# A change to a kernel

A Trainium2 kernel in raw Bass. Each change is traced through the code before it is run; then its result is given, and at the end why.

## The inputs

From the reference program:

~~~python
kernel_name = 'mk_macaron_d1_jaxref_r4_4761e6'
_drawn_inputs = setup_inputs
def setup_inputs(seed: int=0):
    np.random.seed(seed)
    _w = jnp.asarray
    def _L0_attn_setup():
        import jax, jax.numpy as jnp
        import numpy as np
        H = 256
        B_SZ = 4
        L = 512
        key = jax.random.key(seed)
        ks = jax.random.split(key, 7)
        s_in = 1.0 / np.sqrt(H)
        x = jax.random.normal(ks[0], (B_SZ, L, H), dtype=jnp.float32)
        W_proj = jax.random.uniform(ks[1], (4 * H, H), minval=-s_in, maxval=s_in, dtype=jnp.float32)
        W_delta = jax.random.uniform(ks[2], (H, H), minval=-s_in, maxval=s_in, dtype=jnp.float32)
        b_delta = jax.random.uniform(ks[3], (H,), minval=-s_in, maxval=s_in, dtype=jnp.float32)
        A = 0.02 * jax.random.normal(ks[4], (1, 1, H), dtype=jnp.float32)
        Bp = 0.02 * jax.random.normal(ks[5], (1, H, 1), dtype=jnp.float32)
        D = jnp.ones((1,), dtype=jnp.float32)
        return {'x': x, 'W_proj': W_proj, 'A': A, 'Bp': Bp, 'D': D, 'W_delta': W_delta, 'b_delta': b_delta}
    _L0_attn_in = _L0_attn_setup()
    def _L0_ffn_setup():
        import math
        import jax, jax.numpy as jnp
        import numpy as np
        CAPACITY_FACTOR = 1.25
        key = jax.random.key(seed)
        ks = jax.random.split(key, 5)
        B, S, H, F, E = (4, 1024, 256, 256, 32)
        scale_in = 1.0 / math.sqrt(H)
        scale_mid = 1.0 / math.sqrt(F)
        return {'x': jax.random.normal(ks[0], (B, S, H), dtype=jnp.float32), 'w_router': jax.random.normal(ks[1], (H, E), dtype=jnp.float32) * scale_in, 'w_gate': jax.random.normal(ks[2], (E, H, F), dtype=jnp.float32) * scale_in, 'w_up': jax.random.normal(ks[3], (E, H, F), dtype=jnp.float32) * scale_in, 'w_down': jax.random.normal(ks[4], (E, F, H), dtype=jnp.float32) * scale_mid}
    _L0_ffn_in = _L0_ffn_setup()
    _d = {'L0_attn_x': _L0_attn_in['x'], 'L0_attn_W_proj': _L0_attn_in['W_proj'], 'L0_attn_A': _L0_attn_in['A'], 'L0_attn_Bp': _L0_attn_in['Bp'], 'L0_attn_D': _L0_attn_in['D'], 'L0_attn_W_delta': _L0_attn_in['W_delta'], 'L0_attn_b_delta': _L0_attn_in['b_delta'], 'L0_ffn_w_router': _L0_ffn_in['w_router'], 'L0_ffn_w_gate': _L0_ffn_in['w_gate'], 'L0_ffn_w_up': _L0_ffn_in['w_up'], 'L0_ffn_w_down': _L0_ffn_in['w_down']}
    _x0 = _d['L0_attn_x']
    _d['L0_attn_x'] = jax.random.normal(jax.random.fold_in(jax.random.key(seed), 1), (8, 2048, 256), dtype=_x0.dtype)
    del _x0
    return _d
def setup_inputs(seed=0):
    import zlib
    import numpy as np
    out = dict(_drawn_inputs(seed))
    spreads = {}
    factors = {}
    for name, (base, spread) in spreads.items():
        noise = np.random.default_rng([zlib.crc32(name.encode()), seed]).standard_normal(out[name].shape)
        drawn = base * np.exp(spread * noise) if base else spread * noise
        out[name] = jnp.asarray(drawn.astype(out[name].dtype))
    for name, factor in factors.items():
        out[name] = (out[name] * factor).astype(out[name].dtype)
    return out
~~~

## The kernel

This version passes the check below. Parts that the changes do not touch are left out, as marked.

~~~python
from contextlib import ExitStack
import concourse.bass as bass
from concourse import mybir
ALU = mybir.AluOpType
ACT = mybir.ActivationFunctionType
AX = mybir.AxisListType.X
F32 = mybir.dt.float32
F32R = mybir.dt.float32r
BF16 = mybir.dt.bfloat16
U32 = mybir.dt.uint32
P = 128
H = 256
HC = H // P
E = 32
F = 256
BATCH, SEQ = 8, 2048
T = BATCH * SEQ
NT = T // P
TB = SEQ // P
CAP = -(-5 * T // (4 * E))
ET = CAP // P
DROP = E * CAP
CH = 2
NC = TB // CH
NU = BATCH * NC
CT = CH * P
EPS = 1e-5
SL = CAP // 2
assert CAP % P == 0 and SL >= 256 and SL <= 512
R_ID, R_A, R_B, R_G = H, H + 1, H + 2, H + 3
# ... lines 31 to 36 stand in the diff
    eng.sem_inc(PASSED[eng.engine], 1)
class Count:
    def __init__(self, sem, credit=0):
        self.sem, self.credit = sem, credit
    def at(self, n):
        assert n + self.credit >= 1
        return n + self.credit
    def grant(self, eng):
        eng.sem_inc(self.sem, self.credit)
class Links:
    def __init__(self, sem):
        self.sem, self.n = sem, 0
    def next(self):
        self.n += 1
        return self.n
def macaron(nc, x, w_proj0, w_delta_t, w_c, w_c_t, w_r_t, a_vec, b_vec, d_vec, b_delta,
            w_router, w_gate, w_up, w_down, c_f32, c_bf16, c_u32, out):
    with ExitStack() as ctx:
        names = [0]
        def sb(shape, dt=F32, stack=ctx, name="t"):
            names[0] += 1
            return stack.enter_context(nc.sbuf_tensor(f"{name}_{names[0]}", shape, dt))
        def sem(name):
            names[0] += 1
            return ctx.enter_context(nc.semaphore(f"{name}_{names[0]}"))
        def count(name, credit=0):
            return Count(sem(name), credit)
# ... lines 64 to 75 stand in the diff
        EMPTY = sb([P, E, ET], U32, name="empty")
        FR = 10
# ... lines 78 to 90 stand in the diff
            return ap.unsqueeze(2).to_broadcast([P, ap.shape[1], k])
        class Stream:
            X = sb([P, XR, TB, H], F32, name="x")
            SLOTS = 4 * XR
            loaded = [sem(f"x_in{k}") for k in range(4 * XR)]
            stored = [sem(f"x_out{k}") for k in range(4 * XR)]
# ... lines 97 to 103 left out
            def tile(self, k):
                return self.X[:, (k + 4 * self.first) // TB % XR, k % TB, :]
            def quarter(self, q):
                return self.X[:, (q + self.first) // 4 % XR, 4 * (q % 4):4 * (q % 4) + 4, :]
            def load(self, sp, q):
                use, slot = divmod(q + self.first, self.SLOTS)
                if use:
                    sp.wait_ge(self.stored[slot], 16 * use)
                sp.dma_start(self.quarter(q), self.src[q]).then_inc(self.loaded[slot], 16)
            def arrived(self, eng, q):
                use, slot = divmod(q + self.first, self.SLOTS)
                eng.wait_ge(self.loaded[slot], 16 * (use + 1))
            def store(self, sp, q, based):
                sp.wait_ge(based.sem, based.at(2 * q + 2))
                sp.dma_start(self.dst[q], self.quarter(q)).then_inc(self.stored[(q + self.first) % self.SLOTS], 16)
# ... lines 119 to 121 left out
        class Tail:
            def __init__(self, stack, tag, turn_banks, logit_banks, count_bank, groups, stream, slots):
# ... lines 124 to 127 left out
                gt = CH * max(hi - lo for lo, hi in groups)
# ... lines 129 to 153 left out
                self.ohd = count(f"{tag}_onehot")
                self.cnt = count(f"{tag}_count")
                self.cread = count(f"{tag}_count_read")
# ... lines 157 to 163 stand in the diff
                self.shifted.grant(dve)
                self.ready.grant(dve)
                dve.memset(self.carry[:], 0.0).then_inc(self.carried.sem, 1)
            def dve_stats(self, dve, n):
                lo = self.groups[self.group_of[n]][0]
                for j in range(CH):
                    ins = dve.bn_stats(self.bs[:, self.group_of[n] % 2, CH * (n - lo) + j, :],
                                       self.stream.tile(CH * n + j))
# ... lines 172 to 182 left out
            def pool_rstd(self, pool, g):
# ... lines 184 to 186 left out
                if lo % NC == 0:
                    pool.wait_ge(self.ready.sem, self.ready.at(t - 1))
# ... lines 189 to 192 left out
                links = self.pool_links
# ... lines 194 to 209 left out
            def pool_base(self, pool, n):
                t = n // NC
                pool.wait_ge(self.normed.sem, self.normed.at(n + 1))
                pool.wait_ge(self.scaled.sem, self.scaled.at(self.group_of[n] + 1))
                apart(pool)
                for j in range(CH):
                    k = CH * n % TB + j
                    x_t = self.stream.tile(CH * n + j)
                    ins = nc.gpsimd.tensor_scalar(x_t, x_t, self.s1[:, t % 2, k:k + 1], self.s2[:, t % 2, k:k + 1],
                                                  ALU.mult, ALU.add)
                ins.then_inc(self.based.sem, 1)
            def pool_scatter(self, pool, t, tiles):
                pool.wait_ge(self.ready.sem, self.ready.at(t + 1))
                apart(pool)
                for k in tiles:
                    nc.gpsimd.indirect_dma_start(
                        out=self.slots, out_offset=bass.IndirectOffsetOnAxis(ap=self.slot[:, t % XR, k:k + 1], axis=0),
                        in_=self.xn[:, t % XR, k, :], in_offset=None, bounds_check=DROP - 1, oob_is_err=False,
                    ).then_inc(self.scattered[t % XR], 16)
            def all_scattered(self, pool):
                for k in range(XR):
                    pool.wait_ge(self.scattered[k], 16 * TB * len(range(k, BATCH, XR)))
            def act_setup(self, act):
                self.evac.grant(act)
                self.normed.grant(act)
# ... lines 235 to 241 stand in the diff
                    k = CH * n % TB + j
                    ins = act.activation(self.xn[:, t % XR, k, 0:H], self.stream.tile(CH * n + j), ACT.Identity,
                                         bias=self.nb[:, t % 2, k:k + 1], scale=self.rb[:, t % 2, k:k + 1])
                ins.then_inc(self.normed.sem, 1)
            def act_evac(self, act, n):
                act.wait_ge(self.turned.sem, self.turned.at(n + 1))
# ... lines 248 to 264 stand in the diff
            def pe_setup(self, pe):
                self.logits.grant(pe)
            def pe_turn(self, pe, n):
                pe.wait_ge(self.normed.sem, self.normed.at(n + 1))
# ... lines 269 to 274 left out
                ins.then_inc(self.turned.sem, 1)
# ... lines 276 to 286 left out
            def pe_count(self, pe, t):
# ... lines 288 to 291 left out
                ct = ps[:, self.bc, :].rearrange("p (t e) -> p t e", e=E)
                pe.matmul(ct, ONES, mid(self.carry[:], TB), start=True, stop=False, skip_group_check=True)
                for j in range(TB - 1):
                    pe.matmul(ct[:, j + 1:, :], ONES, mid(self.oh[:, j, :], TB - 1 - j), start=False, stop=False,
# ... lines 296 to 301 stand in the diff
                pe.matmul(ps[:, self.bc, 0:E], ONES, self.carry[:], start=True, stop=True).then_inc(self.total, 1)
            def dve_empty(self, dve):
                links = self.post_links
                free = self.cand[:].rearrange("p t e -> p (t e)")[:, 0:E * ET].rearrange("p (e k) -> p e k", k=ET)
                dve.wait_ge(self.total, 1)
                dve.tensor_tensor(free, mid(PLACE, E), last(ps[:, self.bc, 0:E], ET), ALU.is_ge).then_inc(links.sem, 1)
                dve.wait_ge(links.sem, links.next())
                dve.tensor_scalar(free, free, float(BIG), None, ALU.mult).then_inc(links.sem, 1)
                dve.wait_ge(links.sem, links.next())
                dve.tensor_copy(EMPTY[:], free)
            def post(self, dve, t, step):
                links, s = self.post_links, self.small
                lg = ps[:, self.bl[t % len(self.bl)], :].rearrange("p (t e) -> p t e", e=E)
                ct = ps[:, self.bc, :].rearrange("p (t e) -> p t e", e=E)
                mx, rr, se, gt, ci, acc, t1, t2, std = (s[:, k, :] for k in range(9))
                row = self.xn[:, t % XR]
                if step == 0:
                    dve.wait_ge(self.logits.sem, self.logits.at(NC * t + NC))
                    dve.reduce_max(mx, lg, AX).then_inc(links.sem, 1)
                    dve.wait_ge(links.sem, links.next())
                    dve.tensor_tensor(self.d[:], lg, last(mx, E), ALU.subtract).then_inc(self.shifted.sem, 1)
                if step == 1:
                    dve.wait_ge(self.shifted.sem, self.shifted.at(t + 1))
                    dve.scalar_tensor_tensor(self.cand[:], self.d[:], 0.0, mid(REV, TB), ALU.is_ge,
                                             ALU.mult).then_inc(self.chosen.sem, 1)
                    dve.wait_ge(self.chosen.sem, self.chosen.at(t + 1))
                    dve.reduce_max(rr, self.cand[:], AX).then_inc(links.sem, 1)
                    dve.wait_ge(links.sem, links.next())
                    dve.tensor_tensor(self.oh[:], mid(REV, TB), last(rr, E), ALU.is_equal).then_inc(self.ohd.sem, 1)
                if step == 2:
# ... lines 332 to 335 left out
                    dve.reduce_sum(se, self.d[:], AX).then_inc(links.sem, 1)
                    dve.wait_ge(links.sem, links.next())
                    dve.tensor_scalar(row[:, :, R_A], std, 0.5, None, ALU.add)
                    dve.reciprocal(gt, se).then_inc(links.sem, 1)
                    dve.wait_ge(links.sem, links.next())
                if step == 3:
                    dve.wait_ge(self.cnt.sem, self.cnt.at(t + 1))
                    dve.tensor_tensor(self.cand[:], self.oh[:], ct, ALU.mult).then_inc(self.cread.sem, 1)
                    dve.wait_ge(self.cread.sem, self.cread.at(t + 1))
                    dve.reduce_sum(ci, self.cand[:], AX)
                    dve.reduce_sum(self.cr[:], self.oh[:].rearrange("p t e -> p e t"), AX).then_inc(links.sem, 1)
                    dve.wait_ge(links.sem, links.next())
                    dve.tensor_scalar(acc, ci, float(CAP), None, ALU.is_le)
# ... lines 349 to 363 stand in the diff
            with ExitStack() as st:
                stream = Stream(0, x, x1_rows)
                groups = []
# ... lines 367 to 374 stand in the diff
                WIN = sb([P, 6, H], F32, st, "win")
                DV = sb([P, 1], F32, st, "dv")
                WT = sb([P, 2, H], F32, st, "wt")
                block = st.enter_context(nc.Block())
                @block.sync
                def _(sp):
                    sp.dma_start(CF[:], c_f32).then_inc(s_const, 16)
                    for q in range(4):
                        stream.load(sp, q)
                    sp.dma_start(CB[:], c_bf16).then_inc(s_const, 16)
                    sp.dma_start(TOK[:], c_u32).then_inc(s_const, 16)
                    sp.dma_start(WR[:], w_router.rearrange("(a p) e -> p a e", p=P)).then_inc(s_const, 16)
                    for k, w in enumerate((w_proj0, w_delta_t, w_r_t)):
                        sp.dma_start(WIN[:, 2 * k:2 * k + 2, :], w.rearrange("(a p) e -> p a e", p=P)).then_inc(s_w, 16)
# ... lines 389 to 423 stand in the diff
                        if S < NU:
# ... lines 425 to 440 stand in the diff
                                    if n % 2 == 0:
                                        stream.arrived(dve, n // 2)
# ... lines 443 to 448 stand in the diff
                                              ALU.mult).then_inc(s_prepd, 1)
                            dve.wait_ge(s_prepd, 2)
                            dve.tensor_copy(WA[:, 0:2, :], WT[:])
                            dve.tensor_copy(WA[:, 4:6, :], WIN[:, 4:6, :]).then_inc(s_prepd, 1)
                            dve.wait_ge(s_prepd, 3)
                            dve.tensor_tensor(WA[:, 2:4, :], WT[:], WA[:, 0:2, :].bitcast(F32),
# ... lines 455 to 466 stand in the diff
                                for j in range(HC):
                                    ins = pe.matmul(ps[:, 5, kh * H:(kh + 1) * H], WIN[:, j, kh * P:(kh + 1) * P],
                                                    WIN[:, 2 + j, :], start=(j == 0), stop=(j == HC - 1))
                            ins.then_inc(s_prep, 1)
                        for t in batches(S, POST + 2):
                            tail.pe_count(pe, t)
                        if S < NU:
# ... lines 474 to 482 stand in the diff
        whi = count("e_whi")
        wlo = count("e_wlo", 1)
        masked = count("e_id_masked")
        oidx = count("e_oidx")
        based = count("e_base")
        turned = count("e_turned")
# ... lines 489 to 492 left out
        hm = count("e_h", 2)
        hhi = count("e_hhi")
# ... lines 495 to 506 stand in the diff
                HS = sb([P, 2, HC, CAP], F32R, st, "hs")
                YS = sb([P, YR, ET, H], F32, st, "ys")
                ID = sb([P, 2, ET], U32, st, "id")
                OIDX = sb([P, YR, ET], U32, st, "oidx")
                block = st.enter_context(nc.Block())
                widths = [min(2, ET - 2 * q) * P for q in range(NQ)]
                @block.sync
                def _(sp):
                    views = [w.rearrange("e (a p) f -> e p a f", p=P) for w in (w_gate, w_up, w_down)]
                    slot_rows = slots.rearrange("(e k p) d -> e p k d", p=P, k=ET)
                    def weights(e):
                        sp.wait_ge(wlo.sem, wlo.at(3 * e))
                        for k, v in enumerate(views):
                            sp.dma_start(WRAW[:, 2 * k:2 * k + 2, :], v[e % E]).then_inc(w_in, 16)
                    def slots_in(e):
                        if e >= GR:
                            sp.wait_ge(turned.sem, turned.at(NQ * (e - GR + 1)))
# ... lines 524 to 554 stand in the diff
                @block.scalar
                def _(act):
                    def split_w(e, k):
                        if k == 0:
                            act.wait_ge(w_in, e * 48 + 48)
                            act.wait_ge(yd.sem, yd.at(NQ * (e - 1)))
                        act.copy(WS[:, e % 2, 0, 2 * k:2 * k + 2], WRAW[:, 2 * k:2 * k + 2]).then_inc(whi.sem, 1)
                    def x_hi(e, q):
                        act.wait_ge(turned.sem, turned.at(NQ * e + q + 1))
# ... lines 564 to 567 left out
                    def h_hi(e, m):
                        act.wait_ge(hm.sem, hm.at(4 * e + m + 1))
                        if m == 0:
                            act.wait_ge(yd.sem, yd.at(NQ * e))
# ... lines 572 to 578 stand in the diff
                        for k in range(ET):
                            ins = act.activation(YS[:, e % YR, k, :], XG[:, e % GR, k, 0:H], ACT.Identity,
                                                 bias=XG[:, e % GR, k, R_B:R_B + 1], scale=XG[:, e % GR, k, R_A:R_A + 1])
                        ins.then_inc(based.sem, 1)
# ... lines 583 to 607 left out
                def _(dve):
# ... lines 609 to 616 left out
                    def x_lo(e, q):
                        dve.wait_ge(xhi.sem, xhi.at(NQ * e + q + 1))
# ... lines 619 to 622 left out
                    def h_lo(e, m):
                        dve.wait_ge(hhi.sem, hhi.at(4 * e + m + 1))
                        c, f = divmod(m, 2)
                        s = slice(SL * c, SL * c + SL)
# ... lines 627 to 639 stand in the diff
                        dve.wait_ge(yd.sem, yd.at(NQ * e + q + 1))
                        if q == 0:
                            dve.wait_ge(based.sem, based.at(e + 1))
                            apart(dve)
# ... lines 644 to 648 left out
                        ins.then_inc(ysum.sem, 1)
# ... lines 650 to 653 left out
                    for e in range(first, end):
                        more = e + 1 < end
                        for m in range(5):
                            if m < 4:
                                dve.wait_ge(silu.sem, silu.at(4 * e + m + 1))
                                dve.wait_ge(hlo.sem, hlo.at(4 * e + m - 1))
                                dve.tensor_tensor(HF[:, m % 2, :], ps[:, 3 + 2 * (m % 2), 0:SL], SG[:, m % 2, :],
# ... lines 661 to 667 stand in the diff
                            if m >= 1:
                                h_lo(e, m - 1)
                        if more:
# ... lines 671 to 679 left out
                def _(pe):
                    if turn == 0:
                        for c in (gu, yd):
# ... lines 683 to 689 stand in the diff
                                pe.wait_ge(xlo.sem, xlo.at(NQ * e))
                            for j in range(widths[q] // P):
                                for h in range(HC):
                                    o = h * 2 * P + j * P
                                    ins = pe.transpose(ps[:, q % 2, o:o + P],
                                                       XG[:, e % GR, 2 * q + j, h * P:(h + 1) * P], IDENT)
                            ins.then_inc(turned.sem, 1)
# ... lines 697 to 702 left out
                    for e in range(first, end):
# ... lines 704 to 706 left out
                        for m in range(4):
                            c, f = divmod(m, 2)
                            pe.wait_ge(xlo.sem, xlo.at(NQ * e + (2, NQ)[c]))
# ... lines 710 to 719 left out
                        for q in range(NQ):
# ... lines 721 to 723 left out
                            pe.wait_ge(ysum.sem, ysum.at(NQ * e + q - 1))
# ... lines 725 to 731 left out
        def attention():
            with ExitStack() as st:
                BG, BX, BY, BC = 0, 1, 3, 7
# ... lines 735 to 741 stand in the diff
                A1, B1, BD, NBD, ABD = (VEC[:, k, :] for k in range(5))
                RA, NA, VEA, MNA = (s([P, 2, TB]) for _ in range(4))
                BSA, MVA = s([P, 2, 4, 6]), s([P, 2, 4, 2])
                XA = s([P, TB, H + 1])
# ... lines 746 to 757 left out
                normed = count("a_normed", NC + 1)
# ... lines 759 to 781 left out
                def at(S, lag):
                    return [S - lag] if 0 <= S - lag < NU else []
# ... lines 784 to 835 left out
                def _(act):
# ... lines 837 to 842 left out
                    def a_norm(n):
# ... lines 844 to 848 left out
                        for j in range(CH):
                            k = CH * c + j
                            ins = act.activation(XA[:, k, 0:H], stream.tile(CH * n + j), ACT.Identity,
                                                 bias=NA[:, a % 2, k:k + 1], scale=RA[:, a % 2, k:k + 1])
# ... lines 853 to 998 left out
                def _(pe):
# ... lines 1000 to 1002 left out
                    def gram(n):
# ... lines 1004 to 1007 left out
                        for j in range(CH):
                            x_c = XA[:, CH * c + j, :]
                            first = c == 0 and j == 0
                            end = c == NC - 1 and j == CH - 1
                            pe.matmul(ps[:, BG, 0:H + 1], x_c[:, 0:P], x_c, start=first, stop=end,
                                      skip_group_check=True)
                            ins = pe.matmul(ps[:, BG, H + 1:NG], x_c[:, P:H], x_c[:, P:H + 1], start=False, stop=end,
                                            skip_group_check=True)
# ... lines 1016 to 1027 left out
                    def turn(n):
# ... lines 1029 to 1045 left out
                    def residual(n):
# ... lines 1047 to 1052 left out
                        for j in range(CH):
# ... lines 1054 to 1056 left out
                            for i, src in enumerate((YT, CC)):
                                for h in range(HC):
                                    ins = pe.matmul(ps[:, BY, j * H + h * P:j * H + (h + 1) * P],
                                                    src[:, n % 2, h, j * P:(j + 1) * P], DIAG[:, t % 2, i, h, :],
                                                    start=False, stop=(i == 1 and h == HC - 1),
                                                    skip_group_check=True)
                        ins.then_inc(residual_done.sem, 1)
                    for S in range(FIRST, LAST):
# ... lines 1065 to 1078 left out
                        for t in batches(S, COUNT_AT):
                            if t + 2 < BATCH:
                                pe.wait_ge(sums_read.sem, sums_read.at(t + 3))
# ... lines 1082 to 1090 stand in the diff
           L0_ffn_w_router, L0_ffn_w_gate, L0_ffn_w_up, L0_ffn_w_down):
    import concourse.bacc as bacc
    import ml_dtypes
    import numpy as np
    from concourse.bass_utils import run_bass_kernel_spmd
    def c(a):
        return np.ascontiguousarray(a)
    def halves(v):
        return c(np.asarray(v).reshape(HC, P).T)
    w = np.asarray(L0_attn_W_proj)
# ... lines 1101 to 1108 stand in the diff
        x=c(np.asarray(L0_attn_x).reshape(T, H)), w_proj0=c(w[0:H]), w_delta_t=c(np.asarray(L0_attn_W_delta).T),
        w_c=c(w[2 * H:3 * H]), w_c_t=c(w[2 * H:3 * H].T), w_r_t=c(w[3 * H:4 * H].T), a_vec=halves(L0_attn_A),
        b_vec=halves(L0_attn_Bp), d_vec=c(np.broadcast_to(np.asarray(L0_attn_D).reshape(1, 1), (P, 1))),
        b_delta=halves(L0_attn_b_delta), w_router=c(L0_ffn_w_router), w_gate=c(L0_ffn_w_gate),
        w_up=c(L0_ffn_w_up), w_down=c(L0_ffn_w_down), c_f32=c_f32, c_bf16=c_bf16,
# ... lines 1114 to 1124 left out
~~~

## The check

Each version is built for the chip and then run in the instruction-level simulator with its race detector on. The run must end, and the outputs must be finite and agree with the reference within bounds. A version can fail by a data race, a semaphore race, a deadlock, NaN or inf, wrong values, a read of memory that it has not written, or a refusal by the build. The simulator fills memory that was never written with NaN and refuses most reads of bytes that still belong to an earlier tile. The race detector takes semaphore waits and drains, with what follows from them, as order. Queue order serves between TensorE's matmuls and transposes, except in the row-tile case below; on another engine it does not order a compute instruction's write after an earlier compute instruction's read, whatever the distance. It also counts as data races, when nothing orders them, two engines on one PSUM bank and 32-partition quadrant, reads included; two matmuls from different row tiles of one tiling mode into one bank and quadrant; and two Pool instructions in which different Q7 cores both read or both write the same 16 partitions, the cores being counted from each operand's start partition. A wait on an engine's compute instruction covers its earlier compute instructions. Most reads of SBUF or PSUM bytes last written under another tensor's name are refused, padding included.

## Change 1, to the kernel above

~~~diff
--- before.py
+++ after.py
@@ -31,6 +31,7 @@
 RW = H + 4
 BIG = 3 << 20
 XR = 3
+GR, YR = 3, 3
 NQ4 = NT // 4
 PASSED = {}
 def apart(eng):
@@ -64,12 +65,12 @@
         for eng in (nc.vector, nc.scalar, nc.gpsimd):
             PASSED[eng.engine] = sem("passed")
         x1_rows = nc.dram_tensor("x1_rows", [T, H], F32, kind="Internal").ap()
-        slots1 = nc.dram_tensor("slots1", [DROP, RW], F32, kind="Internal").ap()
-        slots2 = nc.dram_tensor("slots2", [DROP, RW], F32, kind="Internal").ap()
+        xn_rows = nc.dram_tensor("xn_rows", [T, RW], F32, kind="Internal").ap()
+        slots = nc.dram_tensor("slots", [DROP, RW], F32, kind="Internal").ap()
         ps = ctx.enter_context(nc.psum_tensor("ps", [P, 8, 512], F32))
-        NF = 128 + 32 + 8 + ET
+        NF = 128 + 32 + 8 + ET + 1
         CF = sb([P, NF], name="cf")
-        CB = sb([P, 256], BF16, name="cb")
+        CB = sb([P, 256 + NT + P + E * ET], BF16, name="cb")
         TOK = sb([P, NT], U32, name="tok")
         WR = sb([P, HC, E], name="wr")
         WA = sb([P, 8, H], F32R, name="wa")
@@ -78,13 +79,19 @@
         NFILL = DROP // (P * FR)
         ZERO = sb([P, FR * RW], name="zero")
         zeroed = sem("zeroed")
-        filled = [sem(f"filled{k}") for k in range(2)]
+        filled = sem("filled")
+        INV = sb([P, E * ET], U32, name="inv")
+        XG = sb([P, GR, ET, RW], F32, name="xg")
         IDENT = CF[:, 0:128]
         REV = CF[:, 128:160]
         NHALF = CF[:, 160:168]
         PLACE = CF[:, 168:168 + ET]
+        LANE = CF[:, 168 + ET:169 + ET]
         TRI = CB[:, 0:128]
         ONES = CB[:, 128:256]
+        TILE = CB[:, 256:256 + NT]
+        IOTA_P = CB[:, 256 + NT:256 + NT + P]
+        IOTA_S = CB[:, 256 + NT + P:256 + NT + P + E * ET]
         def mid(ap, n):
             return ap.unsqueeze(1).to_broadcast([P, n, ap.shape[1]])
         def last(ap, k):
@@ -157,7 +164,20 @@
                 self.carried = count(f"{tag}_carried")
                 self.ready = count(f"{tag}_slots", 2)
                 self.total = sem(f"{tag}_total")
-                self.scattered = [sem(f"{tag}_scattered{k}") for k in range(XR)]
+                self.out = 16 * (TB if slots is not None else 1)
+                self.scattered = [sem(f"{tag}_rows_out{k}") for k in range(XR)]
+                if slots is None:
+                    self.lanes = s([P, 2, TB], BF16)
+                    self.bits = s([P, 3, TB], U32)
+                    self.each_p = s([P, P, TB], BF16)
+                    self.each_s = s([P, E * ET, TB], BF16)
+                    self.hot_p = s([P, P, TB], BF16)
+                    self.hot_s = s([P, E * ET, TB], BF16)
+                    self.hot_v = s([P, 2, E * ET, TB], BF16)
+                    self.hot = count(f"{tag}_hot")
+                    self.matched = count(f"{tag}_matched")
+                    self.inverted = count(f"{tag}_inverted")
+                    self.invf = s([P, 3, E * ET])
                 self.pool_links = Links(sem(f"{tag}_pool"))
                 self.post_links = Links(sem(f"{tag}_post"))
             def dve_setup(self, dve):
@@ -235,7 +255,7 @@
             def act_norm(self, act, n):
                 t = n // NC
                 if n % NC == 0 and t >= XR:
-                    act.wait_ge(self.scattered[t % XR], 16 * TB * (t // XR))
+                    act.wait_ge(self.scattered[t % XR], self.out * (t // XR))
                 act.wait_ge(self.rdone.sem, self.rdone.at(self.group_of[n] + 1))
                 apart(act)
                 for j in range(CH):
@@ -248,17 +268,6 @@
                 act.wait_ge(self.logits.sem, self.logits.at(n - 1))
                 act.copy(self.xt[:, n % 2].rearrange("p a b c -> p (a b c)"),
                          ps[:, self.bt[n % len(self.bt)], :]).then_inc(self.evac.sem, 1)
-            def act_base(self, act, n):
-                t = n // NC
-                act.wait_ge(self.normed.sem, self.normed.at(n + 1))
-                act.wait_ge(self.scaled.sem, self.scaled.at(self.group_of[n] + 1))
-                apart(act)
-                for j in range(CH):
-                    k = CH * n % TB + j
-                    x_t = self.stream.tile(CH * n + j)
-                    ins = act.activation(x_t, x_t, ACT.Identity, bias=self.s2[:, t % 2, k:k + 1],
-                                         scale=self.s1[:, t % 2, k:k + 1])
-                ins.then_inc(self.based.sem, 1)
             def act_exp(self, act, t):
                 act.wait_ge(self.chosen.sem, self.chosen.at(t + 1))
                 act.activation(self.d[:], self.d[:], ACT.Exp).then_inc(self.expd.sem, 1)
@@ -296,6 +305,48 @@
                               skip_group_check=True)
                 pe.matmul(ct, TRI, self.oh[:], start=False, stop=True,
                           skip_group_check=True).then_inc(self.cnt.sem, 1)
+            def sp_rows(self, sp, t):
+                rows = xn_rows.rearrange("(t j p) d -> t p j d", p=P, j=TB)
+                sp.wait_ge(self.ready.sem, self.ready.at(t + 1))
+                sp.dma_start(rows[t], self.xn[:, t % XR]).then_inc(self.scattered[t % XR], 16)
+            def all_rows(self, sp):
+                for k in range(XR):
+                    sp.wait_ge(self.scattered[k], 16 * len(range(k, BATCH, XR)))
+            def dve_iotas(self, dve):
+                dve.tensor_copy(self.each_p[:], last(IOTA_P, TB))
+                dve.tensor_copy(self.each_s[:], last(IOTA_S, TB)).then_inc(self.matched.sem, 1)
+            def dve_hot(self, dve, t):
+                dve.wait_ge(self.post_links.sem, self.post_links.n)
+                dve.wait_ge(self.matched.sem, self.matched.at(t + 1))
+                if t:
+                    dve.wait_ge(self.inverted.sem, self.inverted.at(t))
+                dve.tensor_tensor(self.hot_s[:], self.each_s[:], mid(self.lanes[:, 1, :], E * ET),
+                                  ALU.is_equal).then_inc(self.matched.sem, 1)
+                dve.tensor_tensor(self.hot_p[:], self.each_p[:], mid(self.lanes[:, 0, :], P), ALU.is_equal)
+                dve.wait_ge(self.matched.sem, self.matched.at(t + 2))
+                dve.tensor_tensor(self.hot_v[:, 0], self.hot_s[:], mid(TILE[:, TB * t:TB * t + TB], E * ET), ALU.mult)
+                dve.tensor_scalar(self.hot_v[:, 1], self.hot_s[:], LANE, None, ALU.mult).then_inc(self.hot.sem, 1)
+            def pe_invert(self, pe, t):
+                pe.wait_ge(self.hot.sem, self.hot.at(t + 1))
+                for j in range(TB):
+                    for v in range(2):
+                        ins = pe.matmul(ps[:, 6, E * ET * v:E * ET * v + E * ET], self.hot_p[:, :, j],
+                                        self.hot_v[:, v, :, j], start=(t == 0 and j == 0 and v == 0),
+                                        stop=(t == BATCH - 1 and j == TB - 1 and v == 1), skip_group_check=True)
+                ins.then_inc(self.inverted.sem, 1)
+            def dve_inverse(self, dve):
+                links = self.post_links
+                a, b, c = (self.invf[:, k, :] for k in range(3))
+                dve.wait_ge(self.inverted.sem, self.inverted.at(BATCH))
+                dve.tensor_copy(a, ps[:, 6, E * ET:2 * E * ET]).then_inc(links.sem, 1)
+                dve.wait_ge(links.sem, links.next())
+                dve.scalar_tensor_tensor(b, ps[:, 6, 0:E * ET], float(P), a, ALU.mult, ALU.add).then_inc(links.sem, 1)
+                dve.wait_ge(links.sem, links.next())
+                dve.tensor_scalar(a, b, float(P) / 2, float(BIG + P), ALU.is_lt, ALU.mult).then_inc(links.sem, 1)
+                dve.wait_ge(links.sem, links.next())
+                dve.scalar_tensor_tensor(c, b, float(-P), a, ALU.add, ALU.add).then_inc(links.sem, 1)
+                dve.wait_ge(links.sem, links.next())
+                dve.tensor_copy(INV[:], c)
             def pe_total(self, pe):
                 pe.wait_ge(self.carried.sem, self.carried.at(BATCH + 1))
                 pe.wait_ge(self.cread.sem, self.cread.at(BATCH))
@@ -349,15 +400,29 @@
                     dve.scalar_tensor_tensor(t1, rr, float(-CAP), ci, ALU.mult, ALU.add).then_inc(links.sem, 1)
                     dve.tensor_tensor(self.carry[:], self.carry[:], self.cr[:], ALU.add).then_inc(self.carried.sem, 1)
                     dve.wait_ge(links.sem, links.next())
-                    dve.scalar_tensor_tensor(t2, t1, float(DROP - 1 - BIG), acc, ALU.add, ALU.mult).then_inc(links.sem, 1)
-                    dve.scalar_tensor_tensor(row[:, :, R_G], gt, 0.5, acc, ALU.mult, ALU.mult)
+                    none = BIG if self.slots is not None else DROP
+                    dve.scalar_tensor_tensor(t2, t1, float(DROP - 1 - none), acc, ALU.add, ALU.mult).then_inc(links.sem, 1)
+                    g = dve.scalar_tensor_tensor(row[:, :, R_G], gt, 0.5, acc, ALU.mult, ALU.mult)
+                    if self.slots is None:
+                        g.then_inc(self.ready.sem, 1)
                     dve.wait_ge(links.sem, links.next())
-                    dve.tensor_scalar(t1, t2, float(BIG), None, ALU.add).then_inc(links.sem, 1)
+                    dve.tensor_scalar(t1, t2, float(none), None, ALU.add).then_inc(links.sem, 1)
                     dve.wait_ge(links.sem, links.next())
-                    dve.tensor_copy(self.slot[:, t % XR, :], t1).then_inc(self.ready.sem, 1)
-        def fill(sp, k, slots, n):
+                    if self.slots is not None:
+                        dve.tensor_copy(self.slot[:, t % XR, :], t1).then_inc(self.ready.sem, 1)
+                    else:
+                        dve.tensor_copy(self.bits[:, 0, :], t1).then_inc(links.sem, 1)
+                        dve.wait_ge(links.sem, links.next())
+                        dve.tensor_scalar(self.bits[:, 1, :], self.bits[:, 0, :], P - 1, None, ALU.bitwise_and)
+                        dve.tensor_scalar(self.bits[:, 2, :], self.bits[:, 0, :], 7, None,
+                                          ALU.logical_shift_right).then_inc(links.sem, 1)
+                        dve.wait_ge(links.sem, links.next())
+                        dve.tensor_copy(self.lanes[:, 0, :], self.bits[:, 1, :])
+                        dve.tensor_copy(self.lanes[:, 1, :], self.bits[:, 2, :]).then_inc(links.sem, 1)
+                        links.next()
+        def fill(sp, n):
             rows = slots.rearrange("(n p k) d -> n p (k d)", p=P, k=FR)
-            sp.dma_start(rows[n], ZERO[:]).then_inc(filled[k], 16)
+            sp.dma_start(rows[n], ZERO[:]).then_inc(filled, 16)
         def batches(S, at):
             return [t for t in range(BATCH) if NC * t + at == S]
         def route():
@@ -367,8 +432,8 @@
                 for t in range(BATCH):
                     w = 2 if t in (0, BATCH - 1) else 4
                     groups += [(NC * t + lo, NC * t + lo + w) for lo in range(0, NC, w)]
-                tail = Tail(st, "p1", (0, 1), (2, 3), 4, groups, stream, slots1)
-                LEAD, POST, SCATTER, BASE = 4, 9, 13, 3
+                tail = Tail(st, "p1", (0, 1), (2, 3), 4, groups, stream, None)
+                LEAD, POST, INVERT, BASE = 4, 9, 14, 3
                 s_const = sem("const_in")
                 s_w = sem("w_in")
                 s_prep, s_prepd = sem("prep"), sem("prep_done")
@@ -389,35 +454,33 @@
                     sp.dma_start(DV[:], d_vec.to_broadcast([P, 1])).then_inc(s_w, 16)
                     for q in range(4, 8):
                         stream.load(sp, q)
-                    sp.wait_ge(zeroed, 1)
-                    for n in range(NFILL):
-                        fill(sp, 0, slots1, n)
-                        if n % 2 == 1 and n // 2 < 4:
-                            stream.load(sp, 8 + n // 2)
-                    for q in range(NQ4):
-                        stream.store(sp, q, tail.based)
-                        if q >= 1 and q - 1 + 4 * XR < NQ4:
-                            stream.load(sp, q - 1 + 4 * XR)
+                    for q in range(8, 4 * XR):
+                        stream.load(sp, q)
+                    for S in range(NU + POST + 4):
+                        if S % 2 == 1 and S // 2 < NQ4:
+                            q = S // 2
+                            stream.store(sp, q, tail.based)
+                            if q >= 1 and q - 1 + 4 * XR < NQ4:
+                                stream.load(sp, q - 1 + 4 * XR)
+                        for t in batches(S, POST + 3):
+                            tail.sp_rows(sp, t)
                     stream.all_stored(sp)
+                    tail.all_rows(sp)
                 @block.gpsimd
                 def _(pool):
                     tail.pool_setup(pool)
-                    nc.gpsimd.memset(ZERO[:], 0.0).then_inc(zeroed, 1)
+                    nc.gpsimd.memset(ZERO[:], 0.0)
+                    nc.gpsimd.memset(XG[:], 0.0).then_inc(zeroed, 1)
                     pool.wait_ge(s_const, 64)
-                    for S in range(-LEAD, NU + SCATTER):
+                    for S in range(-LEAD, NU + BASE):
                         for g, (lo, hi) in enumerate(groups):
                             if lo - LEAD == S:
                                 tail.pool_rstd(pool, g)
-                        if S == SCATTER:
-                            pool.wait_ge(filled[0], 16 * NFILL)
-                        for u in range(NC):
-                            for t in batches(S, SCATTER + u):
-                                tail.pool_scatter(pool, t, (2 * u, 2 * u + 1))
-                    tail.all_scattered(pool)
+                        if 0 <= S - BASE < NU:
+                            tail.pool_base(pool, S - BASE)
                 @block.scalar
                 def _(act):
                     tail.act_setup(act)
-                    tail.based.grant(act)
                     for S in range(NU + 12):
                         for t in batches(S, POST + 2):
                             tail.act_exp(act, t)
@@ -425,16 +488,16 @@
                             tail.act_norm(act, S)
                         if 0 <= S - 1 < NU:
                             tail.act_evac(act, S - 1)
-                        if 0 <= S - BASE < NU:
-                            tail.act_base(act, S - BASE)
                 @block.vector
                 def _(dve):
                     dve.wait_ge(s_const, 64)
                     tail.dve_setup(dve)
-                    for S in range(-LEAD, NU + 13):
+                    for S in range(-LEAD, NU + INVERT):
                         for q in range(4):
                             for t in batches(S, POST + q):
                                 tail.post(dve, t, q)
+                        for t in batches(S, INVERT - 1):
+                            tail.dve_hot(dve, t)
                         for g, (lo, hi) in enumerate(groups):
                             if lo - LEAD == S:
                                 for n in range(lo, hi):
@@ -443,6 +506,7 @@
                                     tail.dve_stats(dve, n)
                                 tail.dve_aggr(dve, g)
                         if S == 2:
+                            tail.dve_iotas(dve)
                             dve.wait_ge(s_prep, 1)
                             dve.tensor_copy(WT[:], ps[:, 5, :].rearrange("p (a b) -> p a b", a=2)).then_inc(s_prepd, 1)
                             dve.tensor_scalar(WIN[:, 4:6, :], WIN[:, 4:6, :], DV[:, 0:1], None,
@@ -455,12 +519,12 @@
                                               ALU.subtract).then_inc(s_prepd, 1)
                             dve.tensor_tensor(WA[:, 6:8, :], WIN[:, 4:6, :], WA[:, 4:6, :].bitcast(F32),
                                               ALU.subtract).then_inc(s_prepd, 1)
-                    tail.dve_empty(dve)
+                    tail.dve_inverse(dve)
                 @block.tensor
                 def _(pe):
                     pe.wait_ge(s_const, 64)
                     tail.pe_setup(pe)
-                    for S in range(NU + 12):
+                    for S in range(NU + INVERT + 1):
                         if S == 4:
                             pe.wait_ge(s_w, 64)
                             for kh in range(HC):
@@ -474,9 +538,9 @@
                             tail.pe_turn(pe, S)
                         if 0 <= S - 1 < NU:
                             tail.pe_logits(pe, S - 1)
-                    tail.pe_total(pe)
+                        for t in batches(S, INVERT):
+                            tail.pe_invert(pe, t)
         NQ = (ET + 1) // 2
-        GR, YR = 3, 3
         w_in = sem("e_w_in")
         xg_in = [sem(f"e_xg_in{r}") for r in range(GR)]
         y_out = [sem(f"e_y_out{r}") for r in range(YR)]
@@ -495,12 +559,14 @@
         hlo = count("e_hlo", 2)
         yd = count("e_y", 2 * NQ)
         ysum = count("e_ysum", 2)
-        def experts(turn, slots, rows):
+        def xg_at(e):
+            first = len(range(e % GR, min(e + 1, E), GR))
+            return 16 * (ET * first + len(range(e % GR, e + 1, GR)) - first)
+        def experts(turn, rows):
             with ExitStack() as st:
                 first, end = turn * E, turn * E + E
                 WRAW = sb([P, 6, F], F32, st, "wraw")
                 WS = sb([P, 2, 2, 6, F], F32R, st, "ws")
-                XG = sb([P, GR, ET, RW], F32, st, "xg")
                 XS = sb([P, 2, HC, CAP], F32R, st, "xs")
                 SG = sb([P, 2, SL], F32, st, "sg")
                 HF = sb([P, 2, SL], F32, st, "hf")
@@ -524,31 +590,53 @@
                             sp.wait_ge(based.sem, based.at(e - GR + 1))
                             sp.wait_ge(ysum.sem, ysum.at(NQ * (e - GR + 1)))
                         sp.dma_start(XG[:, e % GR], slot_rows[e % E]).then_inc(xg_in[e % GR], 16)
-                    slots_in(first)
+                    if turn == 1:
+                        slots_in(first)
                     weights(first)
-                    slots_in(first + 1)
+                    if turn == 1:
+                        slots_in(first + 1)
                     for e in range(first + 1, end):
                         weights(e)
-                        if e + 1 < end:
+                        if turn == 1 and e + 1 < end:
                             slots_in(e + 1)
                         if turn == 0 and e % 2 == 0 and e // 2 - 1 < NFILL:
-                            fill(sp, 1, slots2, e // 2 - 1)
+                            fill(sp, e // 2 - 1)
                     if turn == 0:
-                        fill(sp, 1, slots2, NFILL - 1)
-                        sp.wait_ge(filled[1], 16 * NFILL)
+                        fill(sp, NFILL - 1)
+                        sp.wait_ge(filled, 16 * NFILL)
                 @block.gpsimd
                 def _(pool):
+                    def gather(e):
+                        if e >= GR:
+                            pool.wait_ge(turned.sem, turned.at(NQ * (e - GR + 1)))
+                            pool.wait_ge(based.sem, based.at(e - GR + 1))
+                            pool.wait_ge(ysum.sem, ysum.at(NQ * (e - GR + 1)))
+                        apart(pool)
+                        for k in range(ET):
+                            nc.gpsimd.indirect_dma_start(
+                                out=XG[:, e % GR, k, :], out_offset=None, in_=xn_rows,
+                                in_offset=bass.IndirectOffsetOnAxis(ap=INV[:, ET * e + k:ET * e + k + 1], axis=0),
+                                bounds_check=T - 1, oob_is_err=False,
+                            ).then_inc(xg_in[e % GR], 16)
                     def scatter(e):
-                        pool.wait_ge(oidx.sem, oidx.at(e + 1))
+                        if turn == 1:
+                            pool.wait_ge(oidx.sem, oidx.at(e - E + 1))
                         for q in range(NQ):
                             pool.wait_ge(ysum.sem, ysum.at(NQ * e + q + 1))
                             apart(pool)
                             for k in range(2 * q, 2 * q + widths[q] // P):
+                                place = (INV[:, ET * e + k:ET * e + k + 1] if turn == 0
+                                         else OIDX[:, e % YR, k:k + 1])
                                 nc.gpsimd.indirect_dma_start(
-                                    out=rows, out_offset=bass.IndirectOffsetOnAxis(ap=OIDX[:, e % YR, k:k + 1], axis=0),
+                                    out=rows, out_offset=bass.IndirectOffsetOnAxis(ap=place, axis=0),
                                     in_=YS[:, e % YR, k, :], in_offset=None, bounds_check=T - 1, oob_is_err=False,
                                 ).then_inc(y_out[e % YR], 16)
+                    if turn == 0:
+                        gather(0)
+                        gather(1)
                     for e in range(first, end):
+                        if turn == 0 and e + 2 < end:
+                            gather(e + 2)
                         scatter(e)
                     for k in range(YR):
                         pool.wait_ge(y_out[k], 16 * ET * len(range(k, end, YR)))
@@ -572,7 +660,7 @@
                         c, f = divmod(m, 2)
                         act.copy(HS[:, 0, f, SL * c:SL * c + SL], HF[:, m % 2, :]).then_inc(hhi.sem, 1)
                     def base(e):
-                        act.wait_ge(xg_in[e % GR], 16 * (e // GR + 1))
+                        act.wait_ge(xg_in[e % GR], xg_at(e))
                         if e >= YR:
                             act.wait_ge(y_out[e % YR], 16 * ET * (e // YR))
                         apart(act)
@@ -627,13 +715,13 @@
                         dve.tensor_tensor(HS[:, 1, f, s], HF[:, m % 2, :], HS[:, 0, f, s].bitcast(F32),
                                           ALU.subtract).then_inc(hlo.sem, 1)
                     def out_index(e):
-                        dve.wait_ge(xg_in[e % GR], 16 * (e // GR + 1))
+                        dve.wait_ge(xg_in[e % GR], xg_at(e))
                         if e >= YR:
                             dve.wait_ge(y_out[e % YR], 16 * ET * (e // YR))
                         apart(dve)
                         dve.tensor_scalar(ID[:, e % 2, :], XG[:, e % GR, :, R_ID].bitcast(U32), T - 1, None,
                                           ALU.bitwise_and).then_inc(masked.sem, 1)
-                        dve.wait_ge(masked.sem, masked.at(e + 1))
+                        dve.wait_ge(masked.sem, masked.at(e - E + 1))
                         dve.tensor_tensor(OIDX[:, e % YR, :], ID[:, e % 2, :], EMPTY[:, e % E, :],
                                           ALU.bitwise_or).then_inc(oidx.sem, 1)
                     def y_sum(e, q):
@@ -661,7 +749,7 @@
                                                   ALU.mult).then_inc(hm.sem, 1)
                             if m < 3 and more:
                                 split_w(e + 1, m)
-                            if m == 3:
+                            if m == 3 and turn == 1:
                                 out_index(e)
                             if m == 4 and more:
                                 x_lo(e + 1, 0)
@@ -683,7 +771,7 @@
                             c.grant(pe)
                     def turn_in(e, quads):
                         if quads[0] == 0:
-                            pe.wait_ge(xg_in[e % GR], 16 * (e // GR + 1))
+                            pe.wait_ge(xg_in[e % GR], xg_at(e))
                         for q in quads:
                             pe.wait_ge(xlo.sem, xlo.at(NQ * e + q - 1))
                             if q == 1:
@@ -735,7 +823,7 @@
                 BZ = (2, 6)
                 stream = Stream(1, x1_rows, out)
                 groups = [(2 * q, 2 * q + 2) for q in range(NQ4)]
-                tail = Tail(st, "p3", (4,), (5,), BC, groups, stream, slots2)
+                tail = Tail(st, "p3", (4,), (5,), BC, groups, stream, slots)
                 s = lambda shape, dt=F32, name="a": sb(shape, dt, st, name)
                 WC, WCT = s([P, HC, H]), s([P, HC, H])
                 VEC = s([P, 6, HC])
@@ -1082,9 +1170,9 @@
                             tail.pe_count(pe, t)
                     tail.pe_total(pe)
         route()
-        experts(0, slots1, x1_rows)
+        experts(0, x1_rows)
         attention()
-        experts(1, slots2, out)
+        experts(1, out)
 _ARRAYS = ["x", "w_proj0", "w_delta_t", "w_c", "w_c_t", "w_r_t", "a_vec", "b_vec", "d_vec", "b_delta",
            "w_router", "w_gate", "w_up", "w_down", "c_f32", "c_bf16", "c_u32"]
 def kernel(L0_attn_x, L0_attn_W_proj, L0_attn_A, L0_attn_Bp, L0_attn_D, L0_attn_W_delta, L0_attn_b_delta,
@@ -1101,8 +1189,9 @@
     i, f = np.arange(P), np.float32
     c_f32 = np.concatenate([np.eye(P, dtype=f), np.tile((E - np.arange(E)).astype(f), (P, 1)),
                             np.full((P, 8), -0.5, f),
-                            (i[:, None] + P * np.arange(ET)[None, :]).astype(f)], axis=1)
-    c_bf16 = np.concatenate([(i[:, None] <= i[None, :]).astype(f), np.ones((P, P), f)],
+                            (i[:, None] + P * np.arange(ET)[None, :]).astype(f), i[:, None].astype(f)], axis=1)
+    c_bf16 = np.concatenate([(i[:, None] <= i[None, :]).astype(f), np.ones((P, P), f),
+                             np.tile(np.concatenate([np.arange(NT) + 1, i, np.arange(E * ET)]).astype(f), (P, 1))],
                             axis=1).astype(ml_dtypes.bfloat16)
     c_u32 = c((i[:, None] + P * np.arange(NT)[None, :]).astype(np.uint32))
     arrays = dict(
~~~

### Trace

1. The hunks in order.
 - Constants: `GR, YR` move up.
 - DRAM: `xn_rows` [T, RW] and one `slots` replace `slots1` and `slots2`. `CF` grows by one column and `CB` by 128+128+160 columns.
 - `filled` becomes one semaphore. `INV` and `XG` become global; `LANE`, `TILE`, `IOTA_P` and `IOTA_S` are views.
 - Tail: `self.out`, plus bf16 one-hot buffers and semaphores `hot`, `matched`, `inverted`.
 - `act_norm` waits on `self.out` multiples. `act_base` is deleted.
 - New: `sp_rows`, `all_rows`, `dve_iotas`, `dve_hot`, `pe_invert` (PSUM bank 6), `dve_inverse`.
 - `post` step 3: `none` is DROP without slots, `ready` is raised on the R_G write, and `bits` and `lanes` are written.
 - `fill` takes `n` only.
 - `route`: SP loop rebuilt; Pool runs `pool_base` and an XG memset; Act loses `tail.based.grant(act)` and `act_base`; DVE and PE loops get the inversion.
 - `experts`: `xg_at`, `gather`, INV as scatter place in turn 0, `oidx`/`masked` counts shifted by E.
 - `attention`, calls and host arrays follow.

2. Sizes: T=16384, CAP=640, ET=5, DROP=20480, NT=128, TB=16, NC=8, NU=64, NQ=3. Host columns: `c_f32` 128+32+8+5+1=174=NF; `c_bf16` 128+128+128+128+160=672, equal to 256+NT+P+E*ET. Integers up to 159 are exact in bf16.

3. Inverse arithmetic. A kept token gives `t1` = e·640+ci−1. A dropped one gives 20480, whose bits are lane 0 and column 160, outside 0..159, so it matches nothing. `pe_invert` yields tile+1 in columns 0..159 and lane in 160..319. `dve_inverse`: b = 128·(tile+1)+lane; an empty place gives b=0, a=BIG+128, c=BIG; a filled one gives c = 128·tile+lane. Each instruction there has at most one PSUM tensor input. Values are right.

4. Does accumulation in bank 6 survive? Only t=0, j=0, v=0 has `start`. It clears bits over the bank and quadrants written; v=1 then finds clear bits and overwrites, as the Trainium skill states for PSUM `has_written`. Route's other banks are 0 to 5, and `dve_inverse` reads after `inverted.at(BATCH)`=8. No conflict.

5. `dve_hot` ordering. Iotas raise `matched` to 1; hot_s(t) waits t+1 and raises it to t+2. Links in `post` step 3: each `then_inc(links.sem, 1)` is paired with one `next()`, the last without a wait, and `dve_hot` waits `self.post_links.n`. Post(t) ends at S=12+8t, hot runs at 13+8t, invert at 14+8t. Could lanes be overwritten at S=20+8t while hot_p(t) still reads? Post(t+1, 0) at S=17+8t waits on a later DVE instruction, which covers hot_p. PE reads of hot_p and hot_v are covered by `inverted.at(t)`. Last trip: hot at S=69 (range ends 77), invert at 70 (range ends 78).

6. `ready` now fires on R_G. SP's row DMA waits `ready.at(t + 1)`, covering DVE's earlier column writes. Which engine writes R_ID and R_B is in left-out lines, so that stays open. `act_norm` at t=3 waits `scattered[0]` ≥ 16, delivered by `sp_rows(0)` at SP's S=12. Rows map to (16t+j)·128+p, the token number.

7. Experts. `xg_at(0)`=80, `xg_at(3)`=160, `xg_at(32)`=16·(5·10+1)=816; slot 2 received 10 gathers of 80 in turn 0 and then one load of 16, so 816 agrees. `gather(e+2)` waits for expert e−1's turns, bases and sums, all issued without needing it: no cycle. Skipped indices leave old XG bytes, finite because of the memset, and the same BIG index skips their scatter. `oidx.at(e - E + 1)` starts at 1 in turn 1, where `out_index` alone now runs. These close.

8. Removed code and the semaphore traffic that goes with it. `act_base` took its waits on `normed` and `scaled`; `pool_base` has both. Also removed: `tail.based.grant(act)`. `Count.grant` is `eng.sem_inc(self.sem, self.credit)`, and `at(n)` always returns `n + self.credit`. Who raises the credit of `based` in route now? Printed grants are `shifted` and `ready` in `dve_setup`, `evac` and `normed` in `act_setup`, `logits` in `pe_setup`. The new Pool block has `tail.pool_setup(pool)`, two memsets and `pool.wait_ge(s_const, 64)`, with no grant of `based`.

9. Could `pool_setup`, whose body is left out, already grant it? It is unchanged, and the passing route called it as well as `tail.based.grant(act)`. With a positive credit c, both together would have put the semaphore c ahead, so `store`'s wait at 2q+2+c would have passed after only 2q+2−c real bases; SP could then have stored quarters while Act was still rewriting them, or before. That contradicts a passing version, so `pool_setup` does not grant it.

10. Could the credit be 0? Its definition is among left-out lines. A zero-credit `Count` needs no grant, and the printed zero-credit ones (`ohd`, `cnt`, `cread`) have none printed. An explicit grant line points to a positive credit, which a back-wait protecting two-deep `s1`/`s2` would need. This is the one inference in the argument.

11. Consequence with c>0. `stream.store(sp, 0, ...)` waits `based.at(2)`=2+c. If Pool runs on, the sum can reach that later, but q=31 waits 64+c, while `pool_base` raises `based` only 64 times in total. SP never passes its final store. Any `pool_rstd` wait on `based` for a reused slot would block Pool still earlier; those lines are left out. The stop is the same on every schedule. Until it, stores run late rather than early, so no race is introduced ahead of it.

12. Space. The one-hot buffers add 4096+5120+4096+5120+10240=28672 B, plus `invf` 1920, `lanes` 64 and `bits` 192, in route only. Global `XG` adds 15600 B to route and attention. X is 49152 and ZERO 10400, each row buffer is about 49920. The total cannot be formed from printed lines, but the printed parts leave room under about 208 KiB.

13. Weighing. The inversion, PSUM group, gather counts and slot reuse trace clean. The remaining fault is the missing credit for `based` once its producer moved from Act to Pool: waits at 2q+2+credit against at most 64 increments. The forecast is a hang in the first phase, resting on the credit being positive, as the removed grant implies.

Verdict before the run: it deadlocks (chance of passing: 17 in 100).

### Result

The version deadlocked.

~~~text
DeadlockException: Deadlock detected!
simulate(): machine quiescent with 5 timeline(s) still parked — deadlock:
  Core 0: PL waits for an instruction of its own.
  Core 0: PL is stuck at I-217 (EventSemaphore, just before kernel.py:214): p1_based_84 (Sem156) is 0 and must be >= 1. PL I-276 (TensorScalarPtr, kernel.py:238) would add 1, but comes 43 instructions after this wait, on the same engine; 63 more instructions would add to it.
  Core 0: ACT is stuck at I-842 (EventSemaphore, just before kernel.py:263): p1_rstd_81 (Sem153) is 2 and must be >= 3. PL I-225 (TensorTensor, kernel.py:223) would add 1, but comes 7 instructions after I-217, where PL is stuck; 19 more instructions would add to it.
  Core 0: PE is stuck at I-2081 (EventSemaphore, just before kernel.py:282): p1_normed_83 (Sem155) is 9 and must be >= 10. ACT I-844 (Activation, kernel.py:263) would add 1, but comes 3 instructions after I-842, where ACT is stuck; 63 more instructions would add to it.
  Core 0: DVE is stuck at I-1347 (EventSemaphore, just before kernel.py:199): p1_rstd_81 (Sem153) is 2 and must be >= 3. PL I-225 (TensorTensor, kernel.py:223) would add 1, but comes 7 instructions after I-217, where PL is stuck; 19 more instructions would add to it.
  Core 0: SP is stuck at I-73 (DMACopy, kernel.py:125): p1_based_84 (Sem156) is 0 and must be >= 11. PL I-276 (TensorScalarPtr, kernel.py:238) would add 1, but comes 43 instructions after I-217, where PL is stuck; 63 more instructions would add to it.
~~~

## Trying a fix

Step 8 found it. Pool is parked with `p1_based_84` at 0 where 1 is needed; SP's first store needs 11, so the credit is 9. ACT, DVE and PE wait behind Pool. The repair must restore the grant, on Pool, which now produces `based`.

~~~diff
--- before.py
+++ after.py
@@ -470,4 +470,5 @@
                 def _(pool):
                     tail.pool_setup(pool)
+                    tail.based.grant(pool)
                     nc.gpsimd.memset(ZERO[:], 0.0)
                     nc.gpsimd.memset(XG[:], 0.0).then_inc(zeroed, 1)
~~~

The grant raises `based` to 9 before Pool's first wait for 1; 64 bases then bring it to 73, exactly what the store of q=31 needs. Pool's base of pair n stands at trip n+3, ahead of reuse of the two-deep `s1` and `s2`. No space is added. The risk is a hidden fault in phases never reached: row DMAs on SP against writers in left-out lines, the bank 6 sums, or the gathers. Chance of passing: 75 in 100.

The patched version stopped with an error in the simulator.

~~~text
RuntimeError: Attempt to update semaphore #132 e_xg_in2_43 but it's being used by a software dma
~~~

### A second try, on top of the first

The first fault is gone: the credit no longer stops Pool in route. Another fault, which it hid, now shows. The message names `e_xg_in2`, third of the three `xg_in` semaphores. In turn 0 the added `gather` issues indirect DMAs from Pool, the software queue, on `xg_in[e % GR]`. In turn 1 `slots_in(first)` is the first load; e is 32, and 32 % 3 is 2, so SP's hardware-queue DMA raises that same semaphore and is refused. Step 7 checked the sum 816 but not whether both kinds of DMA may feed it. `xg_in[0]` and `xg_in[1]` have the same slip at e=33 and e=34. A repair needs one set per turn, with counts restarting in turn 1: 80 per expert for gathers, 16 for loads. Choosing the set inside `experts` mends `base`, `out_index` and `turn_in` together.

~~~diff
--- before.py
+++ after.py
@@ -544,5 +544,5 @@
         NQ = (ET + 1) // 2
         w_in = sem("e_w_in")
-        xg_in = [sem(f"e_xg_in{r}") for r in range(GR)]
+        xg_sems = [[sem(f"e_xg_in{k}_{r}") for r in range(GR)] for k in range(2)]
         y_out = [sem(f"e_y_out{r}") for r in range(YR)]
         whi = count("e_whi")
@@ -563,8 +563,9 @@
         def xg_at(e):
             first = len(range(e % GR, min(e + 1, E), GR))
-            return 16 * (ET * first + len(range(e % GR, e + 1, GR)) - first)
+            return 16 * (ET * first if e < E else len(range(e % GR, e + 1, GR)) - first)
         def experts(turn, rows):
             with ExitStack() as st:
                 first, end = turn * E, turn * E + E
+                xg_in = xg_sems[turn]
                 WRAW = sb([P, 6, F], F32, st, "wraw")
                 WS = sb([P, 2, 2, 6, F], F32R, st, "ws")
~~~

Each semaphore now has one kind of DMA. `xg_at(31)` is 80·11=880; `xg_at(32)` and `xg_at(33)` are 16, each slot's first load in turn 1. All three printed waits use `xg_at`. The change takes three more semaphores of the chip's 256; `p1_based` is already number 156 and attention's counts follow, so that total is a risk. Races in phases not yet judged, or a left-out use of the old list, could still appear. Chance of passing: 75 in 100.

The patched version passed the check.

The check passed: `based` has its 9 again, and each `xg_in` semaphore takes one kind of DMA. The patch cures both faults and gives up no overlap, only three semaphores. The second cause's "A repair needs one set per turn" is too strong: issuing the turn 1 loads from Pool would also leave one kind. The first try's "on Pool" is too strong as well: kept in the Act block, the grant would serve too, since Pool's first wait on `based` stands before its first base. The semaphore limit held. The two halves of the last patch were not tested apart, and the patched version was not run on a chip.

## Why change 1 failed

The first rule comes from `Count` in the code: `at(n)` always adds the credit and `grant` alone supplies it, so every credited count must be granted once, at a point that no wait on that count holds back. Before the change the grant stood in the Act block, ahead of Act's own bases, and Pool only waited.

A chip would hang too: the debugging page of the Trainium skill names unsatisfiable semaphore waits as a cause of hangs, and the sequencer would wait for a value that nothing supplies.

The second rule is the simulator's: a semaphore that is "being used by a software dma" may not be incremented from elsewhere. The DMA page of the Trainium skill likewise asks for a dedicated semaphore that is 0 at its first DMA use. Before the change SP alone loaded `XG` in both turns, so each `xg_in` counted one kind of DMA. Whether a chip would go wrong on the mix is not shown by these runs.

The trace in hindsight. The forecast was right. Step 8 decided it, by listing the grants after `act_base` and its grant left.

Step 11 is false in "Until it, stores run late rather than early": no store runs, since the q=0 store is already held. Its bound, 64+9=73 against 64 increments, is sound but is not what stopped the run; its aside that `pool_rstd` could block Pool earlier likely is, as that line is left out.

Steps 9 and 10 rested on left-out lines. The first result settles both: nothing granted `based`, and the credit is 9.

Step 7's "These close" is false for the shared `xg_in`. Its total of 816 recounts correctly, but it adds Pool's gathers and SP's load on one semaphore, which the run of the first try refused. Step 13's "gather counts" that "trace clean" and its "remaining fault" fall with it: there were two faults, and the hang in `route` hid the second. The patched version passed with both mended.

To carry over. When the work that raises a credited semaphore moves to another engine, check that the initial grant still stands in some block, ahead of what waits for it, and evaluate the earliest waits at value 0, including those on the producer's own queue. When a DMA moves to another queue, check also which other DMAs raise its semaphore, not only whether the totals agree.
